# A change to a kernel

A Trainium2 kernel in raw Bass. Each change is traced through the code before it is run; then its result is given, and at the end why.

## The inputs

The reference program's inputs, by name, type and shape:

~~~text
x: float32 [4, 512, 512]
ctx_512: float32 [4, 512, 128]
mask_SxS2_bk1: bool [512, 512]
mask_BxS2_bf0: bool [4, 512]
g_xattn: float32 [1]
g_ffn: float32 [1]
L0_xattn_Wq: float32 [128, 128]
L0_xattn_bq: float32 [128]
L0_xattn_Wk: float32 [128, 128]
L0_xattn_bk: float32 [128]
L0_ffn_Wg: float32 [8, 512]
L0_ffn_W1: float32 [8, 256, 512]
L0_ffn_W2: float32 [8, 512, 256]
L0_ffn_W3: float32 [8, 256, 512]
L0_ffn_bias: float32 [8]
~~~

## The kernel

This version passes the check below. Parts that the changes do not touch are left out, as marked.

~~~python
from contextlib import ExitStack
import concourse.bass as bass
from concourse import mybir
F32 = mybir.dt.float32
F32R = mybir.dt.float32r
BF16 = mybir.dt.bfloat16
U8 = mybir.dt.uint8
I32 = mybir.dt.int32
U32 = mybir.dt.uint32
ALU = mybir.AluOpType
ACT = mybir.ActivationFunctionType
AX_X = mybir.AxisListType.X
ds = bass.ds
P = 128
EPS = 1e-5
MASKED = -1e30
LOWEST = -1e29
SCRATCH = 2048
SPARE = 2 * P
def flamingo_routed_block(nc, x, ctx_t, wqk_t, bqk, gains_bias, attn_mask, key_mask, wg_t, w13, w2, out):
    B, S, D = x.shape
    E = w13.shape[1]
    KC = D // P
    NT = S // P
    TOK = B * S
    TILES = TOK // P
# ... lines 27 to 31 left out
    LIST = 2 * TILES + E - 1
    XR = 6
    XG = 3
    GROUPS = (7, 4, 5)
    START = (0, 7, 11)
    END = (7, 11, 16)
    MOST = max(GROUPS)
    SEGMENTS = (7, 8, LIST - 15)
    FIRST = (0, 7, 15, LIST)
# ... lines 41 to 53 stand in the diff
    RPP = ROWS // P
    assert (B, S, D, E, FC) == (4, 512, 512, 8, 2) and ROWS % P == 0
    with ExitStack() as ctx:
# ... lines 57 to 66 left out
        w13_hi = sb("w13_hi", [P, E * W13], F32R)
        w13_lo = sb("w13_lo", [P, E * W13], F32R)
        w2_hi = sb("w2_hi", [P, E * W2], F32R)
# ... lines 70 to 77 stand in the diff
        gt_lo = sb("gt_lo", [P, F], F32R)
        slot = sb("slot", [P, LIST, 2], I32)
        first_phase = w2_hi[:].bitcast(F32)
        def early(first, n):
            return first_phase[:, first * D:(first + n) * D]
        zero_rows = early(0, 1)
        attn_u8 = early(1, 1).bitcast(U8).rearrange("p (t s) -> p t s", t=NT)
# ... lines 85 to 97 stand in the diff
        ident = sb("ident", [P, P])
        ident_bf = sb("ident_bf", [P, P], BF16)
        earlier = sb("earlier", [P, P], BF16)
        ones = sb("ones", [P, P], BF16)
        before = sb("before", [P, E, E], BF16)
        minus_half = sb("minus_half", [P, NT])
# ... lines 104 to 108 left out
        bn1 = sb("bn1", [P, NT, 6])
        mv1 = sb("mv1", [P, NT, 2])
        variances = sb("variances", [P, NT, 2])
        rstds = sb("rstds", [P, NT, 2])
        zmax = sb("zmax", [P, NT])
        nbias = sb("nbias", [P, NT])
        prob_sum = sb("prob_sum", [P, NT])
        rden = sb("rden", [P, NT])
        rgain = sb("rgain", [P, NT])
        sum2 = sb("sum2", [P, NT])
        nmean2 = sb("nmean2", [P, NT])
        sqsum2 = sb("sqsum2", [P, NT])
        tg = sb("tg", [P, 2])
        half_gain = sb("half_gain", [P, 1])
        sig = sb("sig", [P, MOST, E])
        sc = sb("sc", [P, MOST, E])
        compared = sb("compared", [P, 2, MOST, E, E], BF16)
        rank = sb("rank", [P, MOST, E])
        chosen = sb("chosen", [P, TILES, E], BF16)
        chosen_sum = sb("chosen_sum", [P, E], BF16)
        wsum = sb("wsum", [P, MOST])
        wrec = sb("wrec", [P, MOST])
        wts = sb("wts", [P, MOST, E])
        slots_all = sc
        is_choice = sb("is_choice", [P, MOST, 2, E])
        parts = sb("parts", [P, MOST, 2, E])
        slot_of, place = rank[:, :, 0:2].bitcast(I32), rank[:, :, 2:4].bitcast(I32)
        by_tile = rank[:, :, 4:6]
        slot_index = sb("slot_index", [P, 2, MOST, 2], U32)
# ... lines 138 to 148 left out
        list_row = sb("list_row", [P, LIST], I32)
        list_landed = sb("list_landed", [P, LIST], I32)
        landed_base = sb("landed_base", [P, LIST + 1], I32)
# ... lines 152 to 162 stand in the diff
        s_wg_in = sem("s_wg_in")
        s_key_in = sem("s_key_in")
        s_attn_in = sem("s_attn_in")
        s_ctx_in = sem("s_ctx_in")
        s_x_in = [sem(f"s_x_in{r}") for r in range(XR)]
        s_w_in = [sem(f"s_w_in{e}") for e in range(E)]
        s_x1_out = [sem(f"s_x1_out{r}") for r in range(XR)]
        s_xn_out = [sem(f"s_xn_out{r}") for r in range(2)]
# ... lines 171 to 173 left out
        s_xg_in = [sem(f"s_xg_in{r}") for r in range(XG)]
# ... lines 175 to 182 left out
        s_xn = sem("s_xn")
# ... lines 184 to 188 left out
        s_exp = sem("s_exp")
        s_sq = sem("s_sq")
# ... lines 191 to 201 left out
        s_zmax = sem("s_zmax")
# ... lines 203 to 211 left out
        s_slots = sem("s_slots")
# ... lines 213 to 219 left out
        s_scores = sem("s_scores")
        s_neg = sem("s_neg")
        s_xpose = sem("s_xpose")
        s_logits = sem("s_logits")
        s_pos = sem("s_pos")
# ... lines 225 to 235 left out
        def segment(i):
            return sum(i >= first for first in FIRST[1:-1])
        def group_ending(tile):
            return END.index(tile + 1) if tile + 1 in END else None
        def units_in(step):
            done = sum(SPLITS[:step])
            return range(done, done + SPLITS[step])
        def raw(unit):
            first, n = (w13_lo, unit) if unit < 2 * E else (w2_lo, unit - 2 * E)
            return first[:, n * PIECE:(n + 1) * PIECE].bitcast(F32)
        def high(unit):
            first, n = (w13_hi, unit) if unit < 2 * E else (w2_hi, unit - 2 * E)
            return first[:, n * PIECE:(n + 1) * PIECE]
        def low(unit):
            first, n = (w13_lo, unit) if unit < 2 * E else (w2_lo, unit - 2 * E)
            return first[:, n * PIECE:(n + 1) * PIECE]
        def lo_by_dve(unit):
# ... lines 253 to 264 stand in the diff
        def _(sp):
            def load_ctx(b):
                if b > 0:
                    sp.wait_ge(s_proj, 2 * b)
                sp.dma_start(ctx_sb[:], ctx_t[b]).then_inc(s_ctx_in, 16)
            def load_x(tile):
                b, t = divmod(tile, NT)
                sp.dma_start(x_row(tile), x[b, t * P:(t + 1) * P, :]).then_inc(s_x_in[tile % XR], 16)
            def store_xn(tile):
                sp.wait_ge(s_xn, tile + 1)
                sp.dma_start(xn_rows[SPARE + tile * P:SPARE + (tile + 1) * P, :], normed_row(tile)).then_inc(s_xn_out[tile % 2], 16)
            def reuse_x(tile):
                sp.wait_ge(s_x1_out[tile % XR], 16 * (tile // XR + 1))
                load_x(tile + XR)
            def load_slots(i):
                if i >= SLOT_SEMS:
                    sp.wait_ge(s_slot_in[i % SLOT_SEMS], 16 * (i // SLOT_SEMS))
                if i >= FIRST[2] + 4:
                    sp.wait_ge(s_x, i - 8)
                column = sp.value_load(list_row[0:1, i:i + 1], min_val=0, max_val=RPP - 1)
                sp.dma_start(slot[:, i:i + 1, :], by_place[:, ds(column, 1), :]).then_inc(s_slot_in[i % SLOT_SEMS], 16)
            def listed(k):
                sp.wait_ge(s_list, ROWS_LISTED[k])
                for g, n in enumerate(GROUPS):
                    if END[g] <= READY[k]:
                        sp.wait_ge(s_entry_out[g], 16 * 2 * n)
            sp.dma_start(wqk_sb[:], wqk_t).then_inc(s_wqk_in, 16)
            load_ctx(0)
            load_x(0)
            sp.dma_start(bqk_sb[:], bqk).then_inc(s_bqk_in, 16)
            sp.dma_start(key_u8, key_mask).then_inc(s_key_in, 16)
            load_x(1)
            sp.dma_start(gb_sb[:], gains_bias.partition_broadcast(P)).then_inc(s_gains_in, 16)
            for tile in range(2, XR):
                load_x(tile)
            sp.dma_start(wg_sb[:], wg_t).then_inc(s_wg_in, 16)
            load_ctx(1)
            sp.wait_ge(s_set, 1)
            for first in range(0, SPARE, P):
                sp.dma_start(xn_rows[first:first + P, :], zero_rows).then_inc(s_start_out, 16)
                sp.dma_start(out[first:first + P, :], zero_rows).then_inc(s_start_out, 16)
            sp.wait_ge(s_table_start, 2)
            sp.dma_start(by_place.rearrange("p i c -> p (i c)"),
                         table_start.rearrange("p i c -> p (i c)")).then_inc(s_start_out, 16)
            for step in range(TILES + 2):
                if 2 <= step:
# ... lines 311 to 325 stand in the diff
                    load_slots(i)
        @block.gpsimd
        def _(pool):
            def row_scales(step):
                first, last = int(step + 2 < TILES), int(step >= 1)
                ring = (step + 2) % NT
                cols = slice(0 if first else 1, 2 if last else 1)
                if last:
                    pool.wait_ge(s_sq, step)
                    pool.tensor_scalar(variances[:, ring, 1:2], sqsum2[:, (step - 1) % NT:(step - 1) % NT + 1], 1.0 / D, EPS,
                                       ALU.mult, ALU.add).then_inc(s_ve2, 1)
                if first:
                    pool.wait_ge(s_mv1, step + 3)
                    pool.tensor_scalar(variances[:, ring, 0:1], mv1[:, ring, 1:2], EPS, float(P), ALU.add,
# ... lines 340 to 344 left out
                                   ALU.pow).then_inc(s_rstd, 1)
            def row_done(tile):
                pool.wait_ge(s_xn, tile + 1)
# ... lines 348 to 355 stand in the diff
                pool.wait_ge(s_rstd, tile + 4)
                pool.tensor_scalar(normed_row(tile), x_row(tile), nmean2[:, col], rstds[:, (tile + 3) % NT, 1:2],
                                   ALU.add, ALU.mult).then_inc(s_xn, 1)
            def split_lo(unit):
                pool.wait_ge(s_hi, unit + 1)
                pool.tensor_tensor(low(unit), raw(unit), high(unit).bitcast(F32), ALU.subtract).then_inc(s_lo_pool, 1)
            def enter_slots(g, first, last):
                pool.wait_ge(s_slots, 2 * g + 2)
                if g == 0:
                    pool.wait_ge(s_start_out, 80)
                for t, c in ((n // 2, n % 2) for n in range(first, last)):
                    pool.indirect_dma_start(
                        out=table[:, :], out_offset=bass.IndirectOffsetOnAxis(ap=slot_index[:, g % 2, t, c:c + 1], axis=0),
                        in_=entry[:, START[g] + t, c, :], in_offset=None).then_inc(s_entry_out[g], 16)
            def gather(i):
                if i in FIRST:
                    for r in range(2):
                        pool.wait_ge(s_xn_out[r], 16 * len(range(r, READY[segment(i)], 2)))
# ... lines 374 to 379 stand in the diff
                    out=xg[:, i % XG, :], out_offset=None, in_=xn_rows[0:SPARE + P * READY[segment(i)], :],
                    in_offset=bass.IndirectOffsetOnAxis(ap=slot[:, i, 0:1].bitcast(U32), axis=0),
                ).then_inc(s_xg_in[i % XG], 16)
            def add_rows(i):
                if i in FIRST:
                    for r in range(XR):
                        pool.wait_ge(s_x1_out[r], 16 * len(range(r, READY[segment(i)], XR)))
# ... lines 387 to 394 left out
                elif i > 0:
                    pool.wait_ge(s_add[(i - 1) % 2], 16)
                pool.indirect_dma_start(
                    out=out[0:SPARE + P * READY[segment(i)], :],
                    out_offset=bass.IndirectOffsetOnAxis(ap=slot[:, i, 0:1].bitcast(U32), axis=0),
                    in_=y[:, i % 2, :], in_offset=None, compute_op=ALU.add).then_inc(s_add[i % 2], 16)
# ... lines 401 to 427 left out
            for step in range(TILES):
                row_scales(step)
                if step >= 1:
                    normed(step - 1)
                    for unit in units_in(step - 1):
                        if unit in LO_BY_POOL:
# ... lines 434 to 446 stand in the diff
                if i in LATE_SCATTERS:
                    enter_slots(*LATE_SCATTERS[i])
                if i > 0:
# ... lines 450 to 454 left out
        def _(act):
            def project(b):
                for i, (bank_, to) in enumerate(((ps_q, q_sb), (ps_k, k_sb))):
                    act.wait_ge(s_proj, 2 * b + i + 1)
                    if b > 0 and i == 0:
                        act.wait_ge(s_scores, b * NT)
                    act.activation(to, bank_[:], ACT.Identity, bias=bqk_sb[:, i:i + 1]).then_inc(s_qk, 1)
# ... lines 462 to 468 stand in the diff
                act.wait_ge(s_nmean, tile + 1)
                act.activation(ps_s[tile % 2][:], x_row(tile), ACT.Square, bias=nmean2[:, t:t + 1],
                               accum_out=sqsum2[:, t:t + 1]).then_inc(s_sq, 1)
            def store_x1(tile):
                act.wait_ge(s_x1, tile + 1)
                act.dma_start(out[SPARE + tile * P:SPARE + (tile + 1) * P, :], x_row(tile)).then_inc(s_x1_out[tile % XR], 16)
            def transposed(tile):
# ... lines 476 to 483 stand in the diff
                act.wait_ge(s_w_in[e], 16 if unit < 2 * E else 32)
                if unit == 2 * E:
                    act.wait_ge(s_table_start, 2)
                    act.wait_ge(s_start_out, 80)
# ... lines 488 to 511 stand in the diff
                act.wait_ge(s_x, i + 1)
                if i >= 2:
                    act.wait_ge(s_h, i - 1)
                act.copy(xt_hi[:, i % 2].rearrange("p k s -> p (k s)"), ps_x[i % 2][:]).then_inc(s_xhi, 1)
            def hidden_tanh(i):
                act.wait_ge(s_h, i + 1)
# ... lines 518 to 536 stand in the diff
                act.wait_ge(s_x1_out[tile % XR], 16 * (tile // XR + 1))
            def load_weights(n):
                e = n % E
# ... lines 540 to 548 left out
            for t in range(NT):
# ... lines 550 to 552 left out
            act.wait_ge(s_tg, 1)
            act.activation(tg[:], gb_sb[:, 0:2], ACT.Tanh).then_inc(s_tg, 1)
            for step in range(TILES):
# ... lines 556 to 584 stand in the diff
                    gathered_hi(i + 2)
                if i == 1:
                    router_tanh(2)
            weighted_rows(LIST - 1)
        @block.vector
        def _(dve):
            def first_stats(tile):
                col = slice(tile % NT, tile % NT + 1)
                dve.wait_ge(s_x_in[tile % XR], 16 * (tile // XR + 1))
                dve.bn_stats(bn1[:, tile % NT, :], x_row(tile)).then_inc(s_bn1, 1)
                dve.wait_ge(s_bn1, tile + 1)
                dve.bn_aggr(mv1[:, tile % NT, :], bn1[:, tile % NT, :]).then_inc(s_mv1, 1)
# ... lines 597 to 607 stand in the diff
                dve.wait_ge(s_zmax, tile + 1)
                dve.wait_ge(s_rstd, tile + 1)
                dve.tensor_scalar(nbias[:, t:t + 1], zmax[:, t:t + 1], rstds[:, t, 0:1], -1.0, ALU.mult,
                                  ALU.mult).then_inc(s_nb, 1)
            def residual(tile):
                t = tile % NT
                col = slice(t, t + 1)
                row = x_row(tile)
                dve.wait_ge(s_exp, tile + 1)
# ... lines 617 to 620 left out
                dve.scalar_tensor_tensor(out=row, in0=ps_s[tile % 2][:], scalar=rgain[:, col], in1=row, op0=ALU.mult,
                                         op1=ALU.add, accum_out=sum2[:, col]).then_inc(s_x1, 1)
# ... lines 623 to 627 left out
            def router_ranks(g):
# ... lines 629 to 636 left out
                if g > 0:
                    dve.wait_ge(s_slots, 2 * g)
                rank_step(g, 1, dve.tensor_scalar(sig[:, 0:n], sig[:, 0:n], 0.5, 0.5, ALU.mult, ALU.add))
                rank_step(g, 2, dve.tensor_tensor(sc[:, 0:n], sig[:, 0:n], gate_bias, ALU.add))
# ... lines 641 to 643 left out
                rank_step(g, 6, dve.tensor_tensor(above, above, ties, ALU.add))
                dve.tensor_reduce(rank[:, 0:n], above, AX_X, ALU.add).then_inc(s_chosen, 1)
                dve.wait_ge(s_chosen, 3 * g + 1)
                dve.tensor_scalar(chosen[:, START[g]:END[g], :], rank[:, 0:n], 2.0, None, ALU.is_lt).then_inc(s_chosen, 1)
                if g > 0:
                    dve.wait_ge(s_pos, g)
                    dve.tensor_reduce(chosen_sum[:], chosen[:, 0:START[g], :].rearrange("p t e -> p e t"), AX_X,
                                      ALU.add).then_inc(s_chosen, 1)
# ... lines 652 to 656 left out
            def router_weights(g):
                n = GROUPS[g]
                both = [P, n, 2, E]
                weight_step(g, 1, dve.scalar_tensor_tensor(out=wts[:, 0:n], in0=rank[:, 0:n], scalar=2.0, in1=sig[:, 0:n],
                                                           op0=ALU.is_lt, op1=ALU.mult))
                weight_step(g, 2, dve.tensor_reduce(wsum[:, 0:n], wts[:, 0:n], AX_X, ALU.add))
                weight_step(g, 3, dve.reciprocal(wrec[:, 0:n], wsum[:, 0:n]))
                dve.scalar_tensor_tensor(out=wts[:, 0:n], in0=wts[:, 0:n], scalar=half_gain[:],
                                         in1=wrec[:, 0:n].unsqueeze(2).to_broadcast([P, n, E]), op0=ALU.mult,
                                         op1=ALU.mult).then_inc(s_wt, 1)
                weight_step(g, 5, dve.tensor_tensor(is_choice[:, 0:n], rank[:, 0:n].unsqueeze(2).to_broadcast(both),
                                                    choice[:].unsqueeze(1).to_broadcast(both), ALU.is_equal))
                weight_step(g, 6, dve.tensor_tensor(parts[:, 0:n], is_choice[:, 0:n],
                                                    wts[:, 0:n].unsqueeze(2).to_broadcast(both), ALU.mult))
                dve.tensor_reduce(entry[:, START[g]:END[g], :, 1].bitcast(F32), parts[:, 0:n], AX_X,
                                  ALU.add).then_inc(s_slots, 1)
# ... lines 673 to 676 left out
            def router_slots(g):
                n = GROUPS[g]
                last = g == len(GROUPS) - 1
                counts = ps_pos[g][one, n * E:(n + 1) * E].unsqueeze(2).to_broadcast([1, E, TILES])
                edges = tile_edge[one, 0:TILES] if last else tile_edge[one, 1:TILES + 1]
                dve.wait_ge(s_pos, g + 1)
                weight_step(g, 7, dve.tensor_tensor(slots_all[:, 0:n],
                                                    ps_pos[g][:, 0:n * E].rearrange("p (t e) -> p t e", t=n),
                                                    region_start[:].unsqueeze(1).to_broadcast([P, n, E]), ALU.add))
                if END[g] in READY:
                    list_step(READY.index(END[g]), 1,
                              dve.tensor_tensor(full_tiles[one], counts, edges.unsqueeze(1).to_broadcast([1, E, TILES]),
                                                ALU.is_gt if last else ALU.is_ge))
                dve.wait_ge(s_slots, 2 * g + 1)
                weight_step(g, 8, dve.tensor_tensor(parts[:, 0:n], is_choice[:, 0:n],
                                                    slots_all[:, 0:n].unsqueeze(2).to_broadcast([P, n, 2, E]), ALU.mult))
                if g >= 2:
                    dve.wait_ge(s_entry_out[g - 2], 16 * 2 * GROUPS[g - 2])
                weight_step(g, 9, dve.tensor_reduce(slot_of[:, 0:n], parts[:, 0:n], AX_X, ALU.add))
                weight_step(g, 10, dve.tensor_scalar(place[:, 0:n], slot_of[:, 0:n], P - 1, None, ALU.bitwise_and))
                weight_step(g, 11, dve.scalar_tensor_tensor(out=by_tile[:, 0:n], in0=place[:, 0:n], scalar=float(P * RPP - 1),
                                                            in1=slot_of[:, 0:n], op0=ALU.mult, op1=ALU.add))
                dve.tensor_scalar(slot_index[:, g % 2, 0:n], by_tile[:, 0:n], 1.0 / P, None, ALU.mult).then_inc(s_slots, 1)
            def list_tiles(k):
                n, first = SEGMENTS[k], FIRST[k]
                tiles = slice(first, first + n)
                each = [1, n, E - 1]
                list_step(k, 2, dve.tensor_reduce(n_tiles[one], full_tiles[one], AX_X, ALU.add))
                list_step(k, 3, dve.tensor_tensor(unused[one], n_tiles[one], used[one, k, :], ALU.subtract))
                list_step(k, 4, dve.tensor_tensor_scan(tiles_up_to[one], ones_row[one], unused[one], 0.0, ALU.mult, ALU.add))
                list_step(k, 5, dve.tensor_tensor(passed[one, 0:n], position[one, 0:n].unsqueeze(2).to_broadcast(each),
                                                  tiles_up_to[one, 0:E - 1].unsqueeze(1).to_broadcast(each), ALU.is_ge))
                dve.tensor_reduce(list_expert[one, tiles], passed[one, 0:n], AX_X, ALU.add).then_inc(s_list, 1)
                list_step(k, 6, dve.tensor_tensor(row_step[one], used[one, k, 1:E], n_tiles[one, 0:E - 1], ALU.subtract))
                list_step(k, 7, dve.tensor_scalar(row_step[one], row_step[one], float(REGION // P), None, ALU.add))
# ... lines 712 to 714 left out
                list_step(k, 9, dve.tensor_scalar(first_row[one, 0:n], position[one, 0:n], used[one, k, 0:1], None,
                                                  ALU.add))
                list_step(k, 10, dve.tensor_reduce(row_sum[one, 0:n], passed[one, 0:n], AX_X, ALU.add))
                dve.tensor_tensor(list_row[one, tiles], row_sum[one, 0:n], first_row[one, 0:n], ALU.add).then_inc(s_list, 1)
# ... lines 719 to 723 left out
                dve.scalar_tensor_tensor(out=list_landed[one, behind], in0=row_sum[one, 0:m], scalar=16.0,
                                         in1=landed_base[one, begin - 1:first + n - 1], op0=ALU.mult,
                                         op1=ALU.add).then_inc(s_list, 1)
                if k + 1 < len(SEGMENTS):
                    list_step(k, 12, dve.tensor_scalar(taken[one], tiles_up_to[one], float(n), None, ALU.min))
                    list_step(k, 13, dve.tensor_tensor(used[one, k + 1, :], used[one, k, :], taken[one], ALU.add))
                    list_step(k, 14, dve.tensor_tensor(used[one, k + 1, 1:E], used[one, k + 1, 1:E], taken[one, 0:E - 1],
                                                       ALU.subtract))
            def gathered_lo(i):
                dve.wait_ge(s_xhi, i + 1)
                dve.tensor_tensor(xt_lo[:, i % 2].rearrange("p k s -> p (k s)"), ps_x[i % 2][:],
                                  xt_hi[:, i % 2].rearrange("p k s -> p (k s)").bitcast(F32),
                                  ALU.subtract).then_inc(s_xlo, 1)
            def gate_rows(i):
                dve.wait_ge(s_th, i + 1)
                dve.scalar_tensor_tensor(out=gate[:, i % 2, :], in0=gate[:, i % 2, :], scalar=1.0, in1=ps_h[i % 2][:, 0:F],
                                         op0=ALU.add, op1=ALU.mult).then_inc(s_gate, 1)
                dve.wait_ge(s_gate, i + 1)
                dve.tensor_tensor(gate[:, i % 2, :], gate[:, i % 2, :], ps_h[i % 2][:, F:2 * F], ALU.mult).then_inc(s_gated, 1)
# ... lines 743 to 749 left out
            def split_lo(unit):
                dve.wait_ge(s_hi, unit + 1)
                dve.tensor_tensor(low(unit), raw(unit), high(unit).bitcast(F32), ALU.subtract).then_inc(s_lo_dve, 1)
# ... lines 753 to 763 left out
            for step in range(TILES):
# ... lines 765 to 769 left out
                if step > 0:
                    for unit in units_in(step - 1):
                        if lo_by_dve(unit):
                            split_lo(unit)
                if step + 3 < TILES:
                    first_stats(step + 3)
                residual(step)
# ... lines 777 to 805 stand in the diff
            def project(b):
                pe.wait_ge(s_ctx_in, 16 * (b + 1))
                if b > 0:
                    pe.wait_ge(s_qk, 2 * b)
                for i, bank_ in enumerate((ps_q, ps_k)):
                    pe.matmul(bank_[:], wqk_sb[:, i * P:(i + 1) * P], ctx_sb, start=True, stop=True).then_inc(s_proj, 1)
            def scores(tile):
                b, t = divmod(tile, NT)
                pe.wait_ge(s_qk, 2 * b + 2)
                if tile >= 2:
                    pe.wait_ge(s_sq, tile - 1)
                pe.matmul(ps_s[tile % 2][:], q_sb[:, t * P:(t + 1) * P], k_sb, start=True, stop=True).then_inc(s_scores, 1)
            def masks(tile):
                b, t = divmod(tile, NT)
                if tile > 0:
                    pe.wait_ge(s_zmax, tile)
                if b == 0:
                    pe.wait_ge(s_attn_neg, t + 1)
                pe.matmul(ps_neg[:], ident_bf[:], attn_neg[:, t, :], start=True, stop=False)
# ... lines 825 to 831 stand in the diff
                    pe.matmul(ps_early[:], ident_bf[:], attn_neg[:, 0, :], start=True, stop=True)
            def transpose(tile):
                pe.wait_ge(s_xn, tile + 1)
                if tile >= 1:
                    pe.wait_ge(s_xt, tile)
                for k in range(KC):
                    mm = pe.transpose(ps_t[:, k * P:(k + 1) * P], normed_row(tile)[:, k * P:(k + 1) * P], ident[:])
                mm.then_inc(s_xpose, 1)
            def logits(tile):
                g = sum(tile >= end for end in END)
                t = tile - START[g]
                pe.wait_ge(s_xt, tile + 1)
                if t == 0 and g > 0:
                    pe.wait_ge(s_lt, g)
                for k in range(KC):
                    mm = pe.matmul(ps_l[:, t * E:(t + 1) * E], normed_columns(tile)[:, k, :], wg_sb[:, k, :], start=(k == 0),
                                   stop=(k == KC - 1))
                mm.then_inc(s_logits, 1)
            def positions(g):
                n, start = GROUPS[g], START[g]
                where = ps_pos[g]
# ... lines 853 to 860 stand in the diff
                pe.matmul(where[:, 0:n * E], earlier[:], chosen[:, start:start + n, :].rearrange("p t e -> p (t e)"),
                          start=True, stop=False)
                for t in range(n - 1):
                    after = n - 1 - t
                    pe.matmul(where[:, (t + 1) * E:n * E].rearrange("p (t e) -> p t e", e=E), ones[:],
                              chosen[:, start + t, :].unsqueeze(1).to_broadcast([P, after, E]), start=False, stop=False)
                pe.matmul(where[:, 0:n * E].rearrange("p (t e) -> p t e", e=E), ones[:],
                          chosen_sum[:].unsqueeze(1).to_broadcast([P, n, E]), start=False,
                          stop=True).then_inc(s_pos, 1)
            def expert(i):
                if i in FIRST:
                    pe.wait_ge(s_list, EXPERTS_LISTED[segment(i)])
                return pe.value_load(list_expert[0:1, i:i + 1], min_val=0, max_val=E - 1)
            def gathered(i):
                pe.wait_ge(s_xg_in[i % XG], 16 * (i // XG + 1))
                if i >= 2:
                    pe.wait_ge(s_xlo, i - 1)
                elif i == 1:
                    pe.wait_ge(s_qk, 2 * B)
                else:
                    pe.wait_ge(s_slots, 2)
                    pe.wait_ge(s_ls, 1)
                for k in range(KC):
                    mm = pe.transpose(ps_x[i % 2][:, k * P:(k + 1) * P], xg[:, i % XG, k * P:(k + 1) * P], ident[:])
                mm.then_inc(s_x, 1)
            def hidden(i, e):
# ... lines 887 to 894 stand in the diff
                    pe.matmul(ps_h[i % 2][:], xt_hi[:, i % 2, k, :], hi, start=(k == 0), stop=False)
                    pe.matmul(ps_h[i % 2][:], xt_hi[:, i % 2, k, :], lo, start=False, stop=False)
                    mm = pe.matmul(ps_h[i % 2][:], xt_lo[:, i % 2, k, :], hi, start=False, stop=(k == KC - 1))
                mm.then_inc(s_h, 1)
            def gate_transpose(i):
                pe.wait_ge(s_gated, i + 1)
# ... lines 901 to 907 stand in the diff
            def output(i, e):
                pe.wait_ge(s_gt, 2 * i + 2)
                if i >= 2:
                    pe.wait_ge(s_y, i - 1)
# ... lines 912 to 917 stand in the diff
                    hi = w2_hi[:, ds(e * W2 + c * D, D)]
                    lo = w2_lo[:, ds(e * W2 + c * D, D)]
                    pe.matmul(ps_o[i % 2][:], gt_hi[:, cols], hi, start=(c == 0), stop=False)
                    pe.matmul(ps_o[i % 2][:], gt_hi[:, cols], lo, start=False, stop=False)
                    mm = pe.matmul(ps_o[i % 2][:], gt_lo[:, cols], hi, start=False, stop=(c == FC - 1))
# ... lines 923 to 930 left out
            pe.wait_ge(s_wg_in, 16)
            for step in range(TILES):
# ... lines 933 to 952 stand in the diff
            last, e = None, expert(0)
            for i in range(LIST):
# ... lines 955 to 972 stand in the diff
            output(LIST - 1, last)
def kernel(x, ctx_512, mask_SxS2_bk1, mask_BxS2_bf0, g_xattn, g_ffn, L0_xattn_Wq, L0_xattn_bq, L0_xattn_Wk,
# ... lines 975 to 979 left out
    B, S, D = x.shape
    E, F, _ = L0_ffn_W1.shape
# ... lines 982 to 1002 left out
    out = nc.dram_tensor("out", (B * S + SPARE, D), F32, kind="ExternalOutput").ap()
    flamingo_routed_block(nc, *ins, out)
    r = run_bass_kernel_spmd(nc, [arrays], core_ids=[0])
    return r.results[0]["out"][SPARE:].reshape(B, S, D)
~~~

## The check

Each version is built for the chip and then run in the instruction-level simulator with its race detector on. The run must end, and the outputs must be finite and agree with the reference within bounds. A version can fail by a data race, a semaphore race, a deadlock, NaN or inf, wrong values, a read of memory that it has not written, or a refusal by the build. The simulator fills memory that was never written with NaN and refuses most reads of bytes that still belong to an earlier tile. The race detector takes semaphore waits and drains, with what follows from them, as order. Queue order serves between TensorE's matmuls and transposes, except in the row-tile case below; on another engine it does not order a compute instruction's write after an earlier compute instruction's read, whatever the distance. It also counts as data races, when nothing orders them, two engines on one PSUM bank and 32-partition quadrant, reads included; two matmuls from different row tiles of one tiling mode into one bank and quadrant; and two Pool instructions in which different Q7 cores both read or both write the same 16 partitions, the cores being counted from each operand's start partition. A wait on an engine's compute instruction covers its earlier compute instructions. Most reads of SBUF or PSUM bytes last written under another tensor's name are refused, padding included.

## Change 1, to the kernel above

~~~diff
--- before.py
+++ after.py
@@ -41,13 +41,13 @@
     READY = (7, 11, TILES)
     UNITS = 3 * E
     PIECE = W13 // 2
-    SPLITS = (1, 1, 1, 1, 1, 2, 1, 1, 2, 2, 2, 2, 1, 1, 2, 1)
+    SPLITS = (1, 1, 1, 1, 1, 2, 1, 1, 2, 2, 2, 2, 1, 2, 2, 1)
     LO_BY_POOL = (0, 1, 2, 3, 4, 6, 7, 9)
     LOADS = {1: (2,), 2: (3,), 4: (4,), 5: (5,), 6: (6,), 7: (7,), 8: (8, 9), 9: (10, 11), 10: (12,), 11: (13,), 12: (14,),
              13: (15,)}
-    SCATTERS = {9: (0, 0, 3), 10: (0, 3, 6), 11: (0, 6, 10), 12: (0, 10, 14)}
-    LATE_SCATTERS = {0: (1, 6, 8), 4: (2, 0, 2), 5: (2, 2, 3), 6: (2, 3, 5), 7: (2, 5, 6), 8: (2, 6, 8), 9: (2, 8, 9),
-                     10: (2, 9, 10)}
+    SCATTERS = {8: (0, 0, 3), 9: (0, 3, 7), 10: (0, 7, 11), 11: (0, 11, 14)}
+    LATE_SCATTERS = {0: (1, 0, 6), 1: (1, 6, 8), 5: (2, 0, 2), 6: (2, 2, 3), 7: (2, 3, 5), 8: (2, 5, 6), 9: (2, 6, 8),
+                     10: (2, 8, 9), 11: (2, 9, 10)}
     SPINS = 5
     SLOT_SEMS = 16
     ROWS = (E - 1) * REGION + LIST * P
@@ -70,8 +70,8 @@
         w2_lo = sb("w2_lo", [P, E * W2], F32R)
         rows = sb("rows", [P, 2 * XG, D])
         xg = rows[:, 0:XG]
-        y = rows[:, XG:XG + 2]
-        gate = rows[:, XG + 2].rearrange("p (r s) -> p r s", r=2)
+        gate = rows[:, XG].rearrange("p (r s) -> p r s", r=2)
+        y = rows[:, XG + 1:XG + 3]
         xt_hi = sb("xt_hi", [P, 2, KC, P], F32R)
         xt_lo = sb("xt_lo", [P, 2, KC, P], F32R)
         gt_hi = sb("gt_hi", [P, F], F32R)
@@ -85,13 +85,16 @@
         slot_number = early(2, 1)[:, 0:RPP].bitcast(I32)
         key_u8 = early(2, 1)[0:B, 2 * P:2 * P + S // 4].bitcast(U8)
         table_start = early(3, 1)[:, 0:2 * RPP].bitcast(I32).rearrange("p (i c) -> p i c", c=2)
-        ctx_sb = early(6, 1)
-        q_sb = early(7, 1)
-        k_sb = early(8, 1)
+        prob_sb = early(6, 1)
+        xn_even = early(7, 1)
+        ctx_sb = early(8, 1)
         wqk_sb = early(9, 1)[:, 0:2 * P]
         key_neg = early(9, 1)[0:B, 2 * P:D].bitcast(BF16)
         attn_neg = early(10, 2).bitcast(BF16).rearrange("p (t s) -> p t s", t=NT)
-        prob = early(14, 1)
+        q_sb = early(12, 1)
+        k_sb = early(13, 1)
+        xt_sb = early(14, 1)
+        xn_odd = early(15, 1)
         bqk_sb = sb("bqk_sb", [P, 2])
         wg_sb = sb("wg_sb", [P, KC, E])
         gb_sb = sb("gb_sb", [P, 2 + E])
@@ -152,11 +155,11 @@
         bank = [psum(f"bank{i}") for i in range(8)]
         ps_s = bank[0:2]
         ps_neg, ps_t, ps_early, ps_q, ps_k, ps_l = bank[2:]
-        ps_pos = (ps_early[:, 0:(MOST + 1) * E], ps_neg[:, 0:(MOST + 1) * E], ps_l[:, 2 * P:2 * P + (MOST + 1) * E])
-        ps_h = bank[0:2]
+        ps_pos = (ps_early[:, 0:(MOST + 1) * E], ps_l[:, P:P + (MOST + 1) * E], ps_l[:, 2 * P:2 * P + (MOST + 1) * E])
+        ps_h = (bank[5], bank[0])
         ps_g = bank[2]
         ps_x = (bank[4], bank[6])
-        ps_o = (bank[5], bank[3])
+        ps_o = (bank[1], bank[3])
         s_wqk_in = sem("s_wqk_in")
         s_bqk_in = sem("s_bqk_in")
         s_gains_in = sem("s_gains_in")
@@ -253,12 +256,14 @@
             return unit not in LO_BY_POOL
         def x_row(tile):
             return rows[:, (tile + 2) % XR]
+        def prob(tile):
+            return x_row(TILES - 4) if tile >= TILES - 2 else prob_sb
         def normed_row(tile):
-            if tile == TILES - 1:
-                return x_row(TILES - 3)
-            return early(15, 1) if tile % 2 == 0 else early(13, 1)
+            if tile >= TILES - 2:
+                return x_row(tile)
+            return xn_even if tile % 2 == 0 else xn_odd
         def normed_columns(tile):
-            row = x_row(TILES - 2) if tile == TILES - 1 else early(12, 1)
+            row = x_row(tile) if tile >= TILES - 2 else xt_sb
             return row.rearrange("p (k s) -> p k s", k=KC)
         block = ctx.enter_context(nc.Block())
         @block.sync
@@ -311,15 +316,15 @@
                     store_xn(step - 2)
                 if 2 <= step and step - 2 + XR < TILES:
                     reuse_x(step - 2)
-                if step == TILES - 1:
+                if step == TILES - 3:
                     listed(0)
-                    for i in range(4):
+                    for i in range(3):
+                        load_slots(i)
+                elif step == TILES - 2:
+                    for i in range(3, FIRST[1]):
                         load_slots(i)
                 if step % NT == 3 and step // NT + 2 < B:
                     load_ctx(step // NT + 2)
-                if step == TILES - 1:
-                    for i in range(4, FIRST[1]):
-                        load_slots(i)
             for k in (1, 2):
                 listed(k)
                 for i in range(FIRST[k], FIRST[k + 1]):
@@ -348,8 +353,8 @@
                 pool.wait_ge(s_x1_out[tile % XR], 16 * (tile // XR + 1))
             def normed(tile):
                 col = slice(tile % NT, tile % NT + 1)
-                if tile == TILES - 1:
-                    row_done(TILES - 3)
+                if tile >= TILES - 2:
+                    pool.wait_ge(s_x1_out[tile % XR], 16 * (tile // XR + 1))
                 elif tile >= 2:
                     pool.wait_ge(s_xpose, tile - 1)
                     pool.wait_ge(s_xn_out[tile % 2], 16 * (tile // 2))
@@ -374,6 +379,8 @@
                 pool.wait_ge(s_slot_in[i % SLOT_SEMS], 16 * (i // SLOT_SEMS + 1))
                 if i >= XG:
                     pool.wait_ge(s_x, i - XG + 1)
+                elif i == XG - 1:
+                    pool.wait_ge(s_exp, TILES)
                 else:
                     row_done(TILES - XR + i)
                 pool.indirect_dma_start(
@@ -434,13 +441,13 @@
                             split_lo(unit)
                 if step in SCATTERS:
                     enter_slots(*SCATTERS[step])
-            gather(0)
-            gather(1)
+                if step == TILES - 2:
+                    gather(0)
+                    gather(1)
+            gather(2)
             row_scales(TILES)
             normed(TILES - 1)
-            gather(2)
             gather(3)
-            enter_slots(1, 0, 6)
             for i in range(LIST):
                 if i + 4 < LIST:
                     gather(i + 4)
@@ -462,7 +469,7 @@
             def exponentials(tile):
                 t = tile % NT
                 act.wait_ge(s_nb, tile + 1)
-                act.activation(ps_s[tile % 2][:], prob, ACT.Exp, bias=nbias[:, t:t + 1],
+                act.activation(ps_s[tile % 2][:], prob(tile), ACT.Exp, bias=nbias[:, t:t + 1],
                                scale=rstds[:, t, 0:1], accum_out=prob_sum[:, t:t + 1]).then_inc(s_exp, 1)
             def squares(tile):
                 t = tile % NT
@@ -476,8 +483,8 @@
                 act.wait_ge(s_xpose, tile + 1)
                 if tile >= 1:
                     act.wait_ge(s_logits, tile)
-                if tile == TILES - 1:
-                    row_done(TILES - 2)
+                if tile >= TILES - 2:
+                    act.wait_ge(s_xn_out[tile % 2], 16 * (tile // 2 + 1))
                 act.copy(normed_columns(tile).rearrange("p k s -> p (k s)"), ps_t[:]).then_inc(s_xt, 1)
             def split_hi(unit):
                 e = unit // 2 if unit < 2 * E else unit - 2 * E
@@ -488,24 +495,26 @@
                     act.wait_ge(s_attn_neg, NT)
                     act.wait_ge(s_key_neg, 1)
                 if unit == 2 * E + 3:
+                    act.wait_ge(s_exp, TILES - 2)
+                    act.wait_ge(s_xpose, TILES - 3)
+                    act.wait_ge(s_xn_out[0], 16 * (TILES // 2 - 1))
+                if unit == 2 * E + 4:
                     act.wait_ge(s_proj, 2 * B)
-                    act.wait_ge(s_scores, TILES)
-                if unit == 2 * E + 4:
                     act.wait_ge(s_neg, TILES)
                 if unit == 2 * E + 6:
-                    act.wait_ge(s_logits, TILES - 1)
+                    act.wait_ge(s_scores, TILES)
+                if unit == 2 * E + 7:
+                    act.wait_ge(s_logits, TILES - 2)
                     act.wait_ge(s_xpose, TILES - 2)
                     act.wait_ge(s_xn_out[1], 16 * (TILES // 2 - 1))
-                if unit == 2 * E + 7:
-                    act.wait_ge(s_exp, TILES)
-                    act.wait_ge(s_xpose, TILES - 1)
-                    act.wait_ge(s_xn_out[0], 16 * (TILES // 2))
                 act.copy(high(unit), raw(unit)).then_inc(s_hi, 1)
             def router_tanh(g):
                 n = GROUPS[g]
                 act.wait_ge(s_logits, END[g])
                 if g > 0:
                     act.wait_ge(s_wt, WT * g)
+                if g == 2:
+                    act.wait_ge(s_pos, 2)
                 act.activation(sig[:, 0:n].rearrange("p t e -> p (t e)"), ps_l[:, 0:n * E], ACT.Tanh,
                                scale=0.5).then_inc(s_lt, 1)
             def gathered_hi(i):
@@ -518,19 +527,14 @@
                 if i >= 2:
                     act.wait_ge(s_g, i - 1)
                 elif i == 0:
-                    row_done(TILES - 1)
+                    row_done(TILES - 3)
                 act.activation(gate[:, i % 2, :], ps_h[i % 2][:, 0:F], ACT.Tanh, scale=0.5).then_inc(s_th, 1)
             def weighted_rows(i):
                 act.wait_ge(s_o, i + 1)
                 if i >= 2:
                     act.wait_ge(s_add[i % 2], 16 * (i // 2))
                 else:
-                    row_done(TILES - 3 + i)
-                    if i == 0:
-                        act.wait_ge(s_xpose, TILES)
-                        act.wait_ge(s_xn_out[1], 16 * (TILES // 2))
-                    else:
-                        act.wait_ge(s_logits, TILES)
+                    act.wait_ge(s_logits, TILES - 1 + i)
                 act.activation(y[:, i % 2, :], ps_o[i % 2][:], ACT.Copy, scale=slot[:, i, 1:2].bitcast(F32)).then_inc(s_y, 1)
             def row_done(tile):
                 act.wait_ge(s_xn, tile + 1)
@@ -556,29 +560,28 @@
                 exponentials(step)
                 if step % NT == 3 and step // NT + 1 < B:
                     project(step // NT + 1)
+                if step == TILES - 1:
+                    gathered_hi(0)
+                    gathered_hi(1)
                 if step >= 2:
                     transposed(step - 2)
-                for unit in units_in(step)[0:2]:
-                    if unit != 2 * E + 4:
-                        split_hi(unit)
+                for unit in units_in(step):
+                    split_hi(unit)
                 if step == END[0] + 1:
                     router_tanh(0)
                 elif step == END[1] + 1:
                     router_tanh(1)
                 squares(step)
                 store_x1(step)
-                if step == TILES - 2:
-                    split_hi(2 * E + 4)
                 for n in LOADS.get(step, ()):
                     load_weights(n)
-            transposed(TILES - 2)
-            split_hi(UNITS - 2)
-            gathered_hi(0)
-            transposed(TILES - 1)
-            gathered_hi(1)
-            split_hi(UNITS - 1)
             for i in range(LIST):
                 hidden_tanh(i)
+                if i == 0:
+                    split_hi(UNITS - 1)
+                    transposed(TILES - 2)
+                elif i == 1:
+                    transposed(TILES - 1)
                 if i > 0:
                     weighted_rows(i - 1)
                 if i + 2 < LIST:
@@ -597,11 +600,14 @@
             def scores(tile):
                 t = tile % NT
                 dve.wait_ge(s_scores, tile + 1)
-                dve.scalar_tensor_tensor(out=prob, in0=x_row(tile), scalar=mv1[:, t, 0:1],
+                if tile == TILES - 2:
+                    dve.wait_ge(s_xn, TILES - 3)
+                    dve.wait_ge(s_x1_out[(TILES - 4) % XR], 16 * ((TILES - 4) // XR + 1))
+                dve.scalar_tensor_tensor(out=prob(tile), in0=x_row(tile), scalar=mv1[:, t, 0:1],
                                          in1=ps_s[tile % 2][:], op0=ALU.subtract, op1=ALU.mult).then_inc(s_z, 1)
                 dve.wait_ge(s_z, tile + 1)
                 dve.wait_ge(s_neg, tile + 1)
-                dve.tensor_tensor_reduce(prob, prob, ps_neg[:], 1.0, LOWEST, ALU.add,
+                dve.tensor_tensor_reduce(prob(tile), prob(tile), ps_neg[:], 1.0, LOWEST, ALU.add,
                                          ALU.max, zmax[:, t:t + 1]).then_inc(s_zmax, 1)
             def score_bias(tile):
                 t = tile % NT
@@ -777,29 +783,33 @@
                 if step == END[0] + 1:
                     router_ranks(0)
                     router_weights(0)
+                    router_slots(0)
                 elif step == END[0] + 2:
-                    router_slots(0)
                     list_tiles(0)
+            gathered_lo(0)
+            gathered_lo(1)
+            for unit in units_in(TILES - 1):
+                split_lo(unit)
             router_ranks(1)
-            router_weights(1)
-            gathered_lo(0)
-            router_slots(1)
-            gathered_lo(1)
-            for unit in range(2 * E + 5, UNITS):
-                split_lo(unit)
             for i in range(LIST):
                 gate_rows(i)
+                if i == 0:
+                    split_lo(UNITS - 1)
                 if i + 2 < LIST:
                     gathered_lo(i + 2)
                 gated_transposed(i)
                 if i == 0:
+                    router_weights(1)
+                elif i == 1:
+                    router_slots(1)
+                elif i == 2:
                     list_tiles(1)
-                elif i == 2:
+                elif i == 3:
                     router_ranks(2)
-                elif i == 3:
+                elif i == 4:
                     router_weights(2)
                     router_slots(2)
-                elif i == 4:
+                elif i == 5:
                     list_tiles(2)
         @block.tensor
         def _(pe):
@@ -825,7 +835,7 @@
                 pe.matmul(ps_neg[:], ident_bf[0:B, b:b + 1].to_broadcast([B, P]), key_neg, start=False,
                           stop=True).then_inc(s_neg, 1)
             def spin(step):
-                if step > END[0] + 2:
+                if step > END[0] + 1:
                     pe.wait_ge(s_slots, 2)
                     pe.wait_ge(s_ls, 1)
                 for _ in range(SPINS):
@@ -853,8 +863,6 @@
                 counts = where[:, n * E:(n + 1) * E]
                 pe.wait_ge(s_chosen, 3 * g + 3)
                 pe.wait_ge(s_slots, 2 * g)
-                if g == 1:
-                    pe.wait_ge(s_zmax, TILES)
                 pe.matmul(counts, ones[:], chosen_sum[:], start=True, stop=False)
                 for t in range(n):
                     pe.matmul(counts, ones[:], chosen[:, start + t, :], start=False, stop=(t == n - 1))
@@ -887,8 +895,8 @@
                 pe.wait_ge(s_xlo, i + 1)
                 if i >= 2:
                     pe.wait_ge(s_gated, i - 1)
-                else:
-                    pe.wait_ge(s_sq, TILES - 1 + i)
+                elif i == 1:
+                    pe.wait_ge(s_sq, TILES - 1)
                 for k in range(KC):
                     hi = w13_hi[:, ds(e * W13 + k * 2 * F, 2 * F)]
                     lo = w13_lo[:, ds(e * W13 + k * 2 * F, 2 * F)]
@@ -901,7 +909,7 @@
                 if i > 0:
                     pe.wait_ge(s_gt, 2 * i)
                 else:
-                    pe.wait_ge(s_slots, 4)
+                    pe.wait_ge(s_zmax, TILES)
                 for c in range(FC):
                     mm = pe.transpose(ps_g[:, c * P:(c + 1) * P], gate[:, i % 2, c * P:(c + 1) * P], ident[:])
                 mm.then_inc(s_g, 1)
@@ -912,6 +920,7 @@
                 elif i == 1:
                     pe.wait_ge(s_xt, TILES)
                 else:
+                    pe.wait_ge(s_sq, TILES)
                     pe.wait_ge(s_lo_dve, sum(lo_by_dve(unit) for unit in range(UNITS)))
                 for c in range(FC):
                     cols = slice(c * P, (c + 1) * P)
@@ -933,20 +942,17 @@
                 if step + 1 < TILES:
                     scores(step + 1)
                     masks(step + 1)
-                if step == END[0] + 2:
-                    positions(0)
-                elif step % NT == 2 and step // NT + 1 < B:
+                if step % NT == 2 and step // NT + 1 < B:
                     project(step // NT + 1)
                 elif step < TILES - 2:
                     spin(step)
-                if step >= 2:
+                if 2 <= step < TILES - 1:
                     logits(step - 2)
-                if step >= 1:
+                if 1 <= step < TILES - 1:
                     transpose(step - 1)
-            logits(TILES - 2)
+                if step == END[0] + 1:
+                    positions(0)
             gathered(0)
-            positions(1)
-            transpose(TILES - 1)
             gathered(1)
             pe.wait_ge(s_lo_pool, len(LO_BY_POOL))
             pe.wait_ge(s_lo_dve, sum(lo_by_dve(unit) for unit in range(2 * E)))
@@ -955,18 +961,23 @@
                 hidden(i, e)
                 following = expert(i + 1) if i + 1 < LIST else None
                 if i == 0:
-                    logits(TILES - 1)
+                    logits(TILES - 3)
+                    transpose(TILES - 2)
                     gathered(2)
                 elif i == 1:
                     gate_transpose(0)
+                    logits(TILES - 2)
+                    transpose(TILES - 1)
                     gathered(3)
                     output(0, last)
                     gate_transpose(1)
+                    logits(TILES - 1)
+                    positions(1)
                 else:
                     output(i - 1, last)
                     if i + 2 < LIST:
                         gathered(i + 2)
-                    if i == 3:
+                    if i == 4:
                         positions(2)
                     gate_transpose(i)
                 last, e = e, following
~~~

### Trace

1. The diff, hunk by hunk.
- Constants: `SPLITS[13]` goes from 1 to 2. `SCATTERS` moves to steps 8-11. `LATE_SCATTERS` moves to i = 0, 1 and 5-11.
- `rows`: gate takes row 3, y takes rows 4-5.
- `early` rows: prob_sb 6, xn_even 7, ctx 8, q 12, k 13, xt 14, xn_odd 15.
- PSUM: `ps_pos[1]` goes to bank 7, `ps_h` to banks 5 and 0, `ps_o` to banks 1 and 3.
- Helpers: `prob(tile)`, `normed_row` and `normed_columns` use x rows for tiles 14 and 15.
- SP: slots 0-2 load at step 13 and slots 3-6 at step 14.
- Pool: `normed` waits, the `gather(2)` wait, gathers 0 and 1 at step 14, group 1 scatters inside the item loop.
- ACT: `transposed`, `split_hi`, `router_tanh`, `hidden_tanh` and `weighted_rows` waits; issue order.
- DVE: waits in `scores`; router work of groups 1 and 2 later, `router_slots(0)` one step earlier.
- PE: `positions(0)` at step 8, `positions(1)` at i = 1, `positions(2)` at i = 4, logits and transposes in the item loop, changed bank waits.

2. Unit counts. The new `SPLITS` sums to 23. Step 11 takes units 15, 16; step 12 takes 17; step 13 takes 18, 19; step 14 takes 20, 21; step 15 takes 22. Unit 23 is split at i = 0 by `split_hi(UNITS - 1)`. DVE splits `units_in(TILES - 1)` after its loop and 23 at i = 0. Each unit is split once.

3. Are `early` rows overwritten while live? From the row indices, w2 unit 16+n covers early rows 2n and 2n+1.
- Unit 19 covers prob_sb and xn_even. Their last tiles are 13 and 12, met by `s_exp` 14, `s_xpose` 13 and `s_xn_out[0]` 112 (seven even tiles).
- Unit 20 covers ctx, wqk and key_neg: `s_proj` 8, `s_neg` 16. Unit 21 covers attn_neg; the same `s_neg` also follows the last spin, at PE step 13.
- Unit 22 covers q and k: `s_scores` 16.
- Unit 23 covers xt and xn_odd: `s_logits` 14, `s_xpose` 14, `s_xn_out[1]` 112.
All hold.

4. Row reuse. `x_row` places tiles 10..15 in rows 0..5. `prob(14)` writes row 2, tile 12's. DVE first waits `s_xn` 13 and `s_x1_out[0]` 48, so the normalising read and the store have ended. `gather(2)` into row 2 waits `s_exp` 16. Gate row 3 is tile 13's, closed by `row_done(TILES - 3)`. Rows 4 and 5 are normalised in place after `s_x1_out`, refilled by `transposed` after `s_xpose` and `s_xn_out` 128, and taken by y after `s_logits` 15 and 16. No overlap is found.

5. Banks. The Trainium skill's PSUM page says two engines on one bank and quadrant collide, reads included.
- `ps_h[0]`, bank 5: `gathered(1)` waits `s_qk` 8 earlier on PE. `ps_h[1]`, bank 0: `s_sq` 15.
- `ps_o[0]`, bank 1: `s_sq` 16. `ps_o[1]`, bank 3: `s_xt` 16.
- `ps_g`, bank 2: `s_zmax` 16.
- Bank 7 holds logits and both later position sums. `positions(1)` follows `logits(15)` on PE, so no open group loses its written-bits.
- Does `router_tanh(2)` read bank 7 while PE writes or DVE reads it? `s_pos` 2 covers PE. For DVE there is `s_wt` at `WT * 2`; WT's definition is left out, but steps 1-11 are numbered per group, and the value 11 places the wait after the group 1 bank read in `router_slots`.

6. Start of the overlap. `positions(0)` at PE step 8 follows `logits(6)`; DVE's `router_slots(0)` at step 8 waits `s_pos` 1, and Pool's scatter at step 8 waits `s_slots` 2. `normed(7)`, needed by `transpose(7)`, comes before that scatter on Pool. Group 0 scatters are 3+4+4+3 = 14, done at step 11. SP step 13 therefore gets `s_entry_out[0]` 224, and Pool step 14 can gather items 0 and 1. ACT step 15 waits for `gathered(0)` and `gathered(1)`, which PE reaches straight after step 14. No cycle.

7. Items 0 and 1. Pool at i = 0 issues `gather(4)` (needs `s_x` 2), then blocks on `s_slots` 4. DVE raises it in `router_slots(1)` at i = 1, after `positions(1)`. That needs `logits(15)`, `transposed(15)` on ACT at i = 1, and `store_xn(15)`; `normed(15)` and `gather(3)` were issued by Pool before its item loop. It resolves. Group 1 scatters end at Pool i = 1, `list_tiles(1)` runs at DVE i = 2, and `gather(7)` is at Pool i = 3. So segment 1 is entered.

8. Group 2. `positions(2)` at PE i = 4 follows `router_ranks(2)` at DVE i = 3; `router_slots(2)` is at DVE i = 4 and `list_tiles(2)` at i = 5. Scatter counts are 2+1+2+1+2+1+1 = 10, which is 5 tiles times 2. The last, `11: (2, 9, 10)`, is issued in Pool's trip i = 11.

9. Does segment 2 need that scatter earlier? LIST = 2*16 + 8 - 1 = 39, so FIRST = (0, 7, 15, 39). SP runs `for k in (1, 2): listed(k)` before the slot loads of that segment. For k = 2, READY[2] = 16, so the loop in `listed` also waits `s_entry_out[2]` >= 16*2*5 = 160, all ten scatters. `load_slots(15)`, the first increment of `s_slot_in[15]`, follows that wait on SP. No earlier load uses this semaphore: items 0-14 use indices 0-14.

10. Pool order in the item loop is `if i + 4 < LIST: gather(i + 4)`, then `if i in LATE_SCATTERS: enter_slots(*LATE_SCATTERS[i])`. At i = 11 the first is `gather(15)`, which waits `s_slot_in[15]` >= 16*(15//16 + 1) = 16. Only afterwards on the same queue comes `enter_slots(2, 9, 10)`.
- After trip 10, nine scatters have been issued: `s_entry_out[2]` can reach 144, never 160.
- SP stays in `listed(2)` at 144 of 160, so `load_slots(15)` is not issued.
- Pool stays in `gather(15)` at 0 of 16, so the tenth scatter is not issued.

11. Could another queue break this? `.then_inc(s_entry_out[g], 16)` stands only in `enter_slots`, called from Pool. The old table ended at `10: (2, 9, 10)`, after `gather(14)` and one trip before `gather(15)`, so it had no cycle; the shift by one trip removes that margin. Segment 1 kept its margin: group 1 ends at i = 1, `gather(7)` is at i = 3.

12. Weighing. The buffer and bank moves close with their waits, and no race is found before item 15. The cycle between SP's `listed(2)` and Pool's `gather(15)` is independent of timing and data. The forecast is that the run stops with SP and Pool waiting on each other, and the other engines behind them.

Verdict before the run: it deadlocks (chance of passing: 2 in 100).

### Result

The version failed with a semaphore race.

~~~text
SemaphoreRace: Activation (I-2127) waits for semaphore $128 s_xn_out1 >= 112, which can be met by SP (I-224) (incremented it to 112) and also by SP (I-228) (incremented it to 128): on hardware the wait may pass after either.
~~~

## Trying a fix

The message concerns `split_hi(UNITS - 1)`: Activation's `act.wait_ge(s_xn_out[1], 16 * (TILES // 2 - 1))` asks 112, tile 13's store; SP's 128 is tile 15's. Formerly this wait stood before `squares(15)`, and Pool's `row_scales(TILES)`, before `normed(15)`, needs `s_sq` 16. The change moves it to i = 0, after `squares(15)`. Nothing then orders store 15 after the wait or after store 13's completion. `normed(15)` must wait for 112 first; waiting there orders the increments themselves, wherever Activation waits. The same branch gives tile 14 that order on `s_xn_out[0]`. Separately, steps 9 to 11 hold: `gather(15)` precedes the tenth scatter, while `listed(2)` needs `s_entry_out[2]` 160. That scatter must be issued in trip 10.

~~~diff
--- before.py
+++ after.py
@@ -48,5 +48,5 @@
     SCATTERS = {8: (0, 0, 3), 9: (0, 3, 7), 10: (0, 7, 11), 11: (0, 11, 14)}
     LATE_SCATTERS = {0: (1, 0, 6), 1: (1, 6, 8), 5: (2, 0, 2), 6: (2, 2, 3), 7: (2, 3, 5), 8: (2, 5, 6), 9: (2, 6, 8),
-                     10: (2, 8, 9), 11: (2, 9, 10)}
+                     10: (2, 8, 10)}
     SPINS = 5
     SLOT_SEMS = 16
@@ -356,4 +356,5 @@
                 if tile >= TILES - 2:
                     pool.wait_ge(s_x1_out[tile % XR], 16 * (tile // XR + 1))
+                    pool.wait_ge(s_xn_out[tile % 2], 16 * (tile // 2))
                 elif tile >= 2:
                     pool.wait_ge(s_xpose, tile - 1)
~~~

Both added waits ask 112, and the increments to 128 then follow them through `s_xn`. SP issues stores 12 and 13 at steps 14 and 15, behind slot loads that need only group 0, so no cycle appears. Group 2 still has 2+1+2+1+2+2 = 10 scatters, all before `gather(15)`. The remaining risk is another race or bank overlap in the moved buffers or left-out lines, hidden by the first stop; the printed waits show none. Chance of passing: 73 in 100.

The patched version passed the check.

The pass confirms that the two edits together suffice; neither was tested alone, and the patched version was not run on a chip. The wait cures the race for tile 15, giving up the overlap of `normed(15)` with tile 13's store. For tile 14 it is spare: unit 19 precedes `squares(14)`, which `row_scales(15)` awaits. "Formerly this wait stood before `squares(15)`" is false: `split_hi(UNITS - 2)` stood after the loop.

## Why change 1 failed

The deciding rule is the check's on semaphore waits: on a DMA semaphore, an increment that a wait does not count must come after the wait, or after the increments that it counts. The added wait supplies the second order.

A chip would be exposed too. The Trainium skill's DMA page says that a DMA's engines add to its semaphore separately, so with two DMAs on one semaphore the later one can fill the earlier one's count. `high(23)` could then overwrite `xn_odd` while tile 13's store still reads it.

Before the change, too, the wait came after `squares(15)`, so `row_scales(TILES)` did not protect it. The likely protection is that `gather(0)` stood before `normed(15)` and waited for a slot load that SP issued behind `store_xn(13)`. Change 1 puts those loads at steps 13 and 14, ahead of that store.

The trace in hindsight. Step 3 went wrong. It closed unit 23 with "`s_xn_out[1]` 112" and "All hold", taking the count as proof that tile 13's store had ended, without asking whether tile 15's store on the same semaphore could already be in flight. The printed `normed` branch for `tile >= TILES - 2`, which skips the `s_xn_out` wait, and `store_xn`, which waits only for `s_xn`, leave that open. Step 12's "no race is found before item 15" repeats the error.

The cycle of steps 9 to 11 stands in the code, but the run stopped at the race and did not show it. The patched version does not have it: its `LATE_SCATTERS` ends with `10: (2, 8, 10)`, so all ten scatters are issued before `gather(15)`.

To carry over. When a change drops or moves a wait, or changes the order of DMAs, check for every mid-count wait on a DMA semaphore that the next DMA on that semaphore cannot be issued until the earlier one has fully completed, or until the wait has passed.
